# A change to a kernel

A Trainium2 kernel in raw Bass. Each change is traced through the code before it is run; then its result is given, and at the end why.

## The inputs

From the reference program:

~~~python
kernel_name = 'mk_vit_tower_cls_d1_tok_img2048_r4_435e9f'
~~~

The reference program's inputs, by name, type and shape:

~~~text
x: float32 [8, 256, 64, 2]
cls_tok: float32 [1, 1, 512]
L0_tok_log_dt: float32 [256]
L0_tok_B_ri: float32 [256, 64, 2]
L0_tok_inv_A_real: float32 [256, 64]
L0_tok_A_imag: float32 [256, 64]
L0_attn_Wq: float32 [512, 512]
L0_attn_bq: float32 [512]
L0_attn_Wk: float32 [512, 512]
L0_attn_bk: float32 [512]
L0_attn_Wv: float32 [512, 512]
L0_attn_bv: float32 [512]
L0_attn_Wo: float32 [512, 512]
L0_attn_bo: float32 [512]
L0_attn_spiral_weight: float32 [16]
L0_attn_helix_rotation: float32 [512]
L0_ffn_router_w: float32 [512, 8]
L0_ffn_router_b: float32 [8]
L0_ffn_expert_w: float32 [8, 512, 512]
L0_ffn_expert_b: float32 [8, 512]
L0_ffn_out_w: float32 [512, 512]
L0_ffn_out_b: float32 [512]
~~~

## The kernel

This version passes the check below. Parts that the changes do not touch are left out, as marked.

~~~python
from contextlib import ExitStack
import concourse.bass as bass
from concourse import mybir
F32 = mybir.dt.float32
F32R = mybir.dt.float32r
ALU = mybir.AluOpType
ACT = mybir.ActivationFunctionType
AX_X = mybir.AxisListType.X
P = 128
BANK = 512
EPS = 1e-5
TWO_PI_HI = 6.28125
TWO_PI_LO = 0.0019353071795864769
PI_SAFE = 3.1415925
ROUND_MAGIC = 12582912.0
def vit_tower_kernel(nc, x, cls_tok, log_dt, B_ri, inv_A_real, A_imag, Wq, bq, Wk, bk, Wv, bv, Wo, bo,
                     spiral, rot, router_w, router_b, expert_w, expert_b, out_w, out_b, out):
    NB, NH_SSM, NS, _ = x.shape
    D = Wq.shape[0]
    NHEAD = spiral.shape[0]
    DH = D // NHEAD
    NE = router_w.shape[1]
    KC = D // P
    HPC = P // DH
    HALVES = NH_SSM // P
    BODY = HALVES * P
    KEYS = BODY + 1
    KPAD = KEYS + 1
    S2 = 2 * NS
    NA = 8
    NBP = D // NA
    NLOW = NBP // 2
    PIECE = 8
    TILES = NB * HALVES
# ... lines 35 to 42 stand in the diff
        def sem(name):
            return whole.enter_context(nc.semaphore(name))
        ps = whole.enter_context(nc.psum_tensor("ps", [P, 8, BANK], F32))
        ident = sb(whole, "ident", [P, P])
        tok = sb(whole, "tok", [P, TILES + 1, D])
        attn = ExitStack()
        wqT_hi = sb(attn, "wqT_hi", [P, KC, D], F32R)
        wqT_lo = sb(attn, "wqT_lo", [P, KC, D], F32R)
        wkT_hi = sb(attn, "wkT_hi", [P, KC, D], F32R)
# ... lines 52 to 73 left out
        ring = sb(mk, "ring", [P, 2, 2, PIECE, 2, NS])
# ... lines 75 to 81 left out
        at = attn
# ... lines 83 to 105 left out
        negmax = sb(at, "negmax", [P, 4, HALVES])
        rowsum = sb(at, "rowsum", [P, 4, HALVES])
        rrec = sb(at, "rrec", [P, 4, HALVES])
        cstat = sb(at, "cstat", [NHEAD, 4])
        lnst = sb(at, "lnst", [P, HALVES, 6])
        lnmv = sb(at, "lnmv", [P, HALVES, 2])
        lnr = sb(at, "lnr", [P, 2, HALVES])
        mhalf = sb(at, "mhalf", [P, HALVES])
# ... lines 114 to 119 stand in the diff
        late.close()
        setup = ExitStack()
        w_raw2 = sb(setup, "w_raw2", [P, 2, KC, D])
        mask = sb(setup, "mask", [P, KC, P])
        vblk = sb(setup, "vblk", [P, KC, 32])
        bo_row = sb(setup, "bo_row", [1, D])
# ... lines 126 to 129 left out
        ffn = whole
        with ExitStack() as as_loaded:
            ew = sb(as_loaded, "ew", [P, NE, KC, D])
            rw = sb(as_loaded, "rw", [P, KC, NE])
# ... lines 134 to 162 stand in the diff
                  "d_par d_coef d_pow d_rl d_up d_lp d_wlo d_so d_rot d_ln d_x d_loT d_loqk d_max d_rc d_norm "
                  "d_scm d_scn d_ptc d_tck d_ot d_res d_qb d_wvlo d_vb d_u d_fin "
# ... lines 165 to 176 stand in the diff
        def _(sp):
            whole.enter_context(nc.allow_non_contiguous_dma(reason="a few hundred words of parameters"))
            sp.dma_start(ldt[:, :], log_dt.rearrange("(f p) -> p f", p=P)).then_inc(s["ld_par"], 16)
            sp.dma_start(iar[:, :, :], inv_A_real.rearrange("(f p) n -> p f n", p=P)).then_inc(s["ld_par"], 16)
            sp.dma_start(aim[:, :, :], A_imag.rearrange("(f p) n -> p f n", p=P)).then_inc(s["ld_par"], 16)
            sp.dma_start(b_in[:, :, :, :], B_ri.rearrange("(f p) n r -> p f n r", p=P)).then_inc(s["ld_par"], 16)
            sp.dma_start(x_in[:, :, :, :], x[:, 0:P].rearrange("c p n r -> p c n r")).then_inc(s["ld_x0"], 16)
            sp.dma_start(rcol[:, 0, :], rot.rearrange("(k p) -> p k", p=P)).then_inc(s["ld_rot"], 16)
# ... lines 185 to 188 left out
            sp.dma_start(q_bias[:, :], bq.rearrange("(k p) -> p k", p=P)).then_inc(s["ld_rot"], 16)
            sp.dma_start(k_bias[:, :], bk.rearrange("(k p) -> p k", p=P)).then_inc(s["ld_rot"], 16)
            sp.dma_start(w_raw[:, 0, :, :], Wq.rearrange("(o p) i -> p o i", p=P)).then_inc(s["ld_w0"], 16)
            sp.dma_start(w_raw[:, 1, :, :], Wk.rearrange("(o p) i -> p o i", p=P)).then_inc(s["ld_w1"], 16)
            sp.dma_start(bv_col[:, :], bv.rearrange("(k p) -> p k", p=P)).then_inc(s["ld_rot"], 16)
# ... lines 194 to 197 left out
            for hf in range(HALVES):
                for hb in range(NHB):
                    n = hf * NHB + hb
                    sp.wait_ge(s["a_so"], n + 1)
                    sp.dma_start(tok_dram[hf, :, hb * HB:(hb + 1) * HB, :],
                                 so[:, n % 2, :].rearrange("r (h b) -> r h b", h=HB)).then_inc(s_row[n % 2], 16)
                for row in s_row:
                    sp.wait_ge(row, 16 * NHB // 2 * (hf + 1))
                for hp in range(2):
                    for c in range(NB):
                        r0 = hp * 64 + c * NA
                        sp.dma_start(
                            tok[hp * 64:hp * 64 + 64, c * HALVES + hf, :].rearrange("h (a b) -> h a b", a=NA),
                            tok_dram[hf, r0:r0 + NA, :, :].rearrange("a h b -> h a b")).then_inc(s["m_tok"], 16)
            sp.wait_ge(s["t_mm"], HALVES * NHB)
            sp.wait_ge(s["m_tok"], 16 * 2 * NB * HALVES)
            sp.dma_start(w_raw2[:, 0, :, :], Wv.rearrange("(o p) i -> p o i", p=P)).then_inc(s["ld_wv"], 16)
            sp.dma_start(w_raw2[:, 1, :, :], Wo.rearrange("(o p) i -> p o i", p=P)).then_inc(s["ld_wv"], 16)
            sp.dma_start(bo_row[:, :], bo.rearrange("(a d) -> a d", a=1)).then_inc(s["ld_bo"], 16)
# ... lines 217 to 222 stand in the diff
            sp.wait_ge(s["d_fin"], 1)
            sp.dma_start(rw[:, :, :], router_w.rearrange("(k p) e -> p k e", p=P)
                         ).then_inc(s["ld_router"], 16)
            sp.dma_start(rb[:, :], router_b.rearrange("(a n) -> a n", a=1).broadcast_to([P, NE])
                         ).then_inc(s["ld_router"], 16)
            sp.dma_start(ob[:, :], out_b.rearrange("(a n) -> a n", a=1).broadcast_to([P, D])).then_inc(s["ld_bias"], 16)
            sp.dma_start(eb[:, :, :].rearrange("p e d -> p (e d)"),
                         expert_b.rearrange("e d -> (e d)").rearrange("(a n) -> a n", a=1).broadcast_to([P, NE * D])
# ... lines 231 to 237 stand in the diff
                    st = t % 2
                    sp.dma_start(out[t // 2, 1 + st * P:1 + st * P + P, :], tok[:, t, :]).then_inc(s["m_out"], 16)
                else:
                    sp.dma_start(out[:, 0, :], tok[0:NB, CLS, :]).then_inc(s["m_out"], 16)
            sp.wait_ge(s["m_out"], (TILES + 1) * 16)
        @block.gpsimd
        def _(pool):
            pool.memset(tok[:, CLS, :], 0.0).then_inc(s["c_cls"], 1)
            nc.gpsimd.memset(ident[:, :], 0.0).then_inc(s["c_ident"], 1)
            pool.wait_ge(s["c_ident"], 1)
            nc.gpsimd.affine_select(out=ident[:, :], in_=ident[:, :], compare_op=ALU.not_equal, fill=1.0, base=0,
                                    pattern=[[-1, P]], channel_multiplier=1).then_inc(s["c_ident"], 1)
            for hf in range(HALVES):
# ... lines 251 to 258 left out
                base = 6 * hf
# ... lines 260 to 262 left out
                pool.wait_ge(s["p_pow"], base + 2)
                pool.tensor_tensor(cr, cr, ctmp[:, :, :], ALU.subtract).then_inc(s["p_pow"], 1)
                pool.wait_ge(s["p_pow"], base + 3)
                pool.tensor_tensor(ctmp[:, :, :], xi, gr, ALU.mult).then_inc(s["p_pow"], 1)
                pool.tensor_tensor(cim, xr, gi, ALU.mult).then_inc(s["p_pow"], 1)
                pool.wait_ge(s["p_pow"], base + 5)
                pool.tensor_tensor(cim, cim, ctmp[:, :, :], ALU.add).then_inc(s["p_pow"], 1)
                pool.wait_ge(s["p_pow"], base + 6)
                pool.tensor_copy(ctmp[:, 0, 0:1], ident[:, 0:1]).then_inc(s["p_coef"], 1)
            pool.wait_ge(s["t_mm"], HALVES * NHB)
# ... lines 273 to 278 stand in the diff
            pool.memset(pclsT[:, :], 0.0).then_inc(s["c_fix"], 1)
            pool.memset(pccT[:, :], 0.0).then_inc(s["c_fix"], 1)
            pool.memset(e16[:, :], 0.0).then_inc(s["c_fix"], 1)
            pool.memset(u_sb[:, :], 0.0).then_inc(s["c_fix"], 1)
            pool.wait_ge(s["c_fix"], 6)
            pool.affine_select(out=mask[:, :, :], in_=mask[:, :, :], compare_op=ALU.is_ge, fill=0.0, base=0,
                               pattern=[[P, KC], [-DH, P]], channel_multiplier=1).then_inc(s["p_mask"], 1)
            for t, n in ((pclsT, BODY), (pccT, P)):
                pool.affine_select(out=t[:, :], in_=t[:, :], compare_op=ALU.not_equal, fill=1.0, base=-NHEAD,
                                   pattern=[[0, n]], channel_multiplier=1).then_inc(s["c_ones"], 1)
            pool.memset(e16[:, NHEAD:NHEAD + 1], 1.0).then_inc(s["c_ones"], 1)
            pool.wait_ge(s["p_mask"], 1)
            pool.affine_select(out=mask[:, :, :], in_=mask[:, :, :], compare_op=ALU.is_ge, fill=0.0, base=DH - 1,
                               pattern=[[-P, KC], [DH, P]], channel_multiplier=-1).then_inc(s["c_mask"], 1)
            def ln_pow(n):
                pool.wait_ge(s["d_ln"], n * 5 + 5)
                pool.tensor_tensor(lnr[:, 1, :], lnr[:, 0, :], mhalf[:, :], ALU.pow).then_inc(s["p_pow"], 1)
# ... lines 296 to 328 left out
            body(0, True, False)
            with pool.Fori(1, NB - 1) as c:
                body(c, False, False)
# ... lines 332 to 346 stand in the diff
            act.activation(prm[:, 0, :, :], iar[:, :, :], ACT.Exp).then_inc(s["a_exp"], 1)
            act.activation(dt2[:, 0, :], ldt[:, :], ACT.Exp).then_inc(s["a_exp"], 1)
            act.wait_ge(s["d_rot"], 2)
            act.activation(k_scale[:, :], rcol[:, 2, :], ACT.Sin).then_inc(s["a_sin"], 1)
            act.activation(rcol[:, 0, :], rcol[:, 3, :], ACT.Sin).then_inc(s["a_sin"], 1)
            def w_scale(raw, scale):
                for o in range(KC):
                    act.activation(raw[:, o, :], raw[:, o, :], ACT.Copy, scale=scale[:, o:o + 1]
                                   ).then_inc(s["a_wsc"], 1)
            def w_hi(dst, sem_hi, sem_t, n, bank0):
                for ic in range(KC):
                    act.wait_ge(s[sem_t], n * KC + ic + 1)
                    act.activation(dst[:, ic, :], ps[:, bank0 + ic, :], ACT.Copy).then_inc(s[sem_hi], 1)
# ... lines 360 to 366 left out
            def turned(n, dst, col):
# ... lines 368 to 370 left out
            for hf in range(HALVES):
                base = hf * 32
# ... lines 373 to 396 left out
            def hi_qk(c, m, first=False):
                ci, bank = m // 2, 6 + m % 2
                act.wait_ge(s["t_qk"], c * 2 * KC + m + 1)
                if m % 2 == 0:
                    for j in range(HPC):
                        rows = slice(j * DH, (j + 1) * DH)
                        e = act.activation(q_hi[rows, ci * HPC + j, :], ps[rows, bank, 0:BODY], ACT.Identity,
                                           bias=q_bias[rows, ci:ci + 1])
                    if first:
                        e = act.activation(qcls_hi[:, ci, :], ps[:, bank, BODY:KPAD], ACT.Identity,
                                           bias=q_bias[:, ci:ci + 1])
# ... lines 408 to 415 left out
            def exp_unit(c, j):
                act.wait_ge(s["d_max"], c * NHEAD + j + 1)
                for st in range(HALVES):
                    e = act.activation(prb[:, j % 4, st, 0:KEYS], ps[:, 2 * (j % 2) + st, 0:KEYS], ACT.Exp,
                                       bias=negmax[:, j % 4, st:st + 1], accum_out=rowsum[:, j % 4, st:st + 1])
# ... lines 421 to 431 left out
            def body(c, first, last):
                for j in range(NHEAD):
# ... lines 434 to 463 left out
                    if j == 1:
                        act.wait_ge(s["d_scm"], c + 1)
                        act.activation(pc[:, 0:KEYS], ps[0:NHEAD, 6, 0:KEYS], ACT.Exp, bias=cstat[:, 0:1],
                                       accum_out=cstat[:, 1:2]).then_inc(s["a_expc"], 1)
# ... lines 468 to 472 left out
            with act.Fori(1, NB - 1) as c:
# ... lines 474 to 476 left out
            keep_pt(last, NHEAD - 2)
            keep_pt(last, NHEAD - 1)
            hi_ot(last, 3)
# ... lines 480 to 524 stand in the diff
            def link(ins):
                n_par[0] += 1
                ins.then_inc(s["d_par"], 1)
                dve.wait_ge(s["d_par"], n_par[0])
            dve.wait_ge(s["ld_rot"], 16 * (4 + HPC))
            for i, (dst, shift) in enumerate(((2, 0.0), (3, 0.25))):
                t = prm[:, 7, 0, i * 16:i * 16 + KC]
                link(dve.tensor_scalar(t, rcol[:, 0, :], 1.0 / (TWO_PI_HI + TWO_PI_LO), shift, ALU.mult, ALU.add))
# ... lines 533 to 581 left out
            def step(ins):
                n_pow[0] += 1
                ins.then_inc(s["d_pow"], 1)
                dve.wait_ge(s["d_pow"], n_pow[0])
# ... lines 586 to 673 left out
            def lo_qk(c, m, first=False):
                ci, bank = m // 2, 6 + m % 2
# ... lines 676 to 679 left out
                if m % 2 == 0:
                    for j in range(HPC):
                        rows, h = slice(j * DH, (j + 1) * DH), ci * HPC + j
# ... lines 683 to 709 left out
            def top(c, j):
                dve.wait_ge(s["t_s"], c * NHEAD + j + 1)
                dve.tensor_reduce(negmax[:, j % 4, :], ps[:, 2 * (j % 2):2 * (j % 2) + 2, 0:KEYS], AX_X, ALU.max,
                                  negate=True).then_inc(s["d_max"], 1)
# ... lines 714 to 809 left out
            dve.tensor_tensor(oc_lo[:, :, 0:NB], ocls[:, :, :], oc_hi[:, :, 0:NB].bitcast(F32), ALU.subtract
                              ).then_inc(s["d_qb"], 1)
            residual(last, 0, 6)
            residual(last, 1, 7)
# ... lines 814 to 924 stand in the diff
            def w_turn(raw, sem_t, bank0):
                for ic in range(KC):
                    for o in range(KC):
                        mm = pe.transpose(ps[:, bank0 + ic, o * P:(o + 1) * P], raw[:, o, ic * P:(ic + 1) * P], ident[:, :])
# ... lines 929 to 934 left out
            def turn(n, parts):
                if n >= 4:
                    pe.wait_ge(s["a_tr"], n - 3)
                for k, part in enumerate(parts):
                    for q in range(4):
                        mm = pe.matmul(ps[:, n % 4, q * P:(q + 1) * P], part(q), ident[:, :], is_transpose=True,
                                       start=(k == 0 and q == 0), stop=(k == len(parts) - 1 and q == 3),
                                       skip_group_check=True)
                mm.then_inc(s["t_tr"], 1)
            for hf in range(HALVES):
                base = hf * 32
# ... lines 946 to 960 left out
                for hb in range(NHB):
# ... lines 962 to 964 left out
                    for i in range(HB):
                        for hp in range(2):
                            h = hp * 64 + hb * HB + i
                            bank = 4 + 2 * (n % 2) + i // 8
# ... lines 969 to 972 left out
            def split3(out_ap, lhs, rhs, start, stop, skip=False):
                (lh, ll), (rh, rl) = lhs, rhs
                for i, (a, b) in enumerate(((lh, rh), (ll, rh), (lh, rl))):
                    mm = pe.matmul(out_ap, a, b, start=start and i == 0, stop=stop and i == 2, skip_group_check=skip)
                return mm
# ... lines 978 to 1170 left out
            pe.matmul(ps[:, 6, :], pccT[:, :], u_sb[:, :], start=True, stop=False)
            for ic in range(KC):
                mm = split3(ps[:, 6, :], (oc_hi[:, ic, :], oc_lo[:, ic, :]), (woT_hi[:, ic, :], woT_lo[:, ic, :]),
# ... lines 1174 to 1229 stand in the diff
        'L0_ffn_expert_w', 'L0_ffn_expert_b', 'L0_ffn_out_w', 'L0_ffn_out_b']
_OUTS = [((8, 257, 512), 'float32')]
def kernel(**inputs):
# ... lines 1233 to 1249 left out
~~~

## The check

Each version is built for the chip and then run in the instruction-level simulator with its race detector on. The run must end, and the outputs must be finite and agree with the reference within bounds. A version can fail by a data race, a semaphore race, a deadlock, NaN or inf, wrong values, a read of memory that it has not written, or a refusal by the build. The simulator fills memory that was never written with NaN and refuses most reads of bytes that still belong to an earlier tile.

## Change 1, to the kernel above

~~~diff
--- before.py
+++ after.py
@@ -35,8 +35,15 @@
     CLS = TILES
     HB = 16
     NHB = P // 2 // HB
+    SEL = 2
+    NT = TILES + 1
+    COLS = NT * SEL
+    SLOTS = (SEL * NB * KEYS + NE * (P - 1)) // P
+    LOOPED = NT // 2
+    assert SLOTS % 4 == 0 and NT % 2 == 1
     QK_SLOT = {j: () for j in range(NHEAD)} | {9: (0,), 10: (1,), 11: (2,), 12: (3,), 13: (4,), 14: (5,), 15: (6, 7)}
     assert S2 == P and NBP * NA == D and NB * NA == 64 and HALVES == 2 and DH == 32
+    CHOSEN_STEP, ROUTE_STEPS = 11, 46
     with ExitStack() as whole:
         def sb(scope, name, shape, dt=F32):
             return scope.enter_context(nc.sbuf_tensor(name, shape, dt))
@@ -114,6 +121,7 @@
         ones = sb(at, "ones", [P, HALVES, HPC])
         qblk_hi = sb(at, "qblk_hi", [P, KC, P], F32R)
         qblk_lo = sb(at, "qblk_lo", [P, KC, P], F32R)
+        zero_row = sb(at, "zero_row", [P, D])
         late = ExitStack()
         prb = sb(late, "prb", [P, 4, HALVES, KPAD])
         pts = sb(late, "pts", [P, 8, HALVES, KPAD])
@@ -134,29 +142,43 @@
         ew_lo = sb(ffn, "ew_lo", [P, NE, KC, D], F32R)
         rw_lo = sb(ffn, "rw_lo", [P, KC, NE], F32R)
         ew_hi = sb(ffn, "ew_hi", [P, NE, KC, D], F32R)
-        ow = sb(ffn, "ow", [P, KC, D])
         rw_hi = sb(ffn, "rw_hi", [P, KC, NE], F32R)
         eb = sb(ffn, "eb", [P, NE, D])
         ob = sb(ffn, "ob", [P, D])
         rb = sb(ffn, "rb", [P, NE])
-        iota = sb(ffn, "iota", [P, NE])
-        xn = sb(ffn, "xn", [P, D])
-        xnT_hi = sb(ffn, "xnT_hi", [P, KC, P], F32R)
-        xnT_lo = sb(ffn, "xnT_lo", [P, KC, P], F32R)
-        act_out = sb(ffn, "act_out", [P, 2, D])
-        comb = sb(ffn, "comb", [P, D])
-        combT = sb(ffn, "combT", [P, KC, P])
-        st2 = sb(ffn, "st2", [P, 6])
-        mv2 = sb(ffn, "mv2", [P, 2])
-        rs2 = sb(ffn, "rs2", [P, 2])
-        mh2 = sb(ffn, "mh2", [P, 1])
-        lg = sb(ffn, "lg", [P, NE])
-        probs = sb(ffn, "probs", [P, NE])
-        rstat = sb(ffn, "rstat", [P, 4])
-        top8 = sb(ffn, "top8", [P, 8])
-        idx8 = sb(ffn, "idx8", [P, 8], mybir.dt.uint32)
-        idxf = sb(ffn, "idxf", [P, 2])
-        gates = sb(ffn, "gates", [P, 2, NE])
+        rows = sb(ffn, "rows", [P, 4, D])
+        mean_var = sb(ffn, "mean_var", [P, NT, 2])
+        rstd = sb(ffn, "rstd", [P, NT])
+        gates = sb(ffn, "gates", [P, NT, SEL])
+        slot_of = sb(ffn, "slot_of", [P, COLS], mybir.dt.uint32)
+        expert_of = sb(ffn, "expert_of", [P, SLOTS], mybir.dt.int32)
+        with ExitStack() as at_end:
+            combT = sb(at_end, "combT", [P, 2, KC, P])
+            comb = sb(at_end, "comb", [P, D])
+        xnT_hi = sb(ffn, "xnT_hi", [P, 2, KC, P], F32R)
+        xnT_lo = sb(ffn, "xnT_lo", [P, 2, KC, P], F32R)
+        with ExitStack() as at_end:
+            ow = sb(at_end, "ow", [P, KC, D])
+        rt = ffn
+        before = sb(rt, "before", [P, P])
+        all_one = sb(rt, "all_one", [P, P])
+        iota_e = sb(rt, "iota_e", [P, NE])
+        iota_s = sb(rt, "iota_s", [P, SLOTS])
+        valid = sb(rt, "valid", [P, 1])
+        spare = sb(rt, "spare", [P, SEL])
+        mh2 = sb(rt, "mh2", [P, NT])
+        st2 = sb(rt, "st2", [P, NT, 6])
+        probs = sb(rt, "probs", [P, NT, NE])
+        rsum = sb(rt, "rsum", [P, 3, NT])
+        top8 = sb(rt, "top8", [P, NT, 8])
+        idx8 = sb(rt, "idx8", [P, NT, 8], mybir.dt.uint32)
+        idxf = sb(rt, "idxf", [P, NT, SEL])
+        chosen = sb(rt, "chosen", [P, COLS, NE])
+        cum = sb(rt, "cum", [P, 2, COLS, NE])
+        cnt = sb(rt, "cnt", [P, NE])
+        tile0 = sb(rt, "tile0", [P, NE + 1])
+        slotf = sb(rt, "slotf", [P, COLS])
+        reached = sb(rt, "reached", [P, SLOTS, NE])
         s = {}
         for n in ("c_cls c_zero ld_par ld_x0 ld_x1 ld_w0 ld_w1 ld_cls ld_rot ld_wv ld_bo c_ident c_ones c_fix c_mask "
                   "a_exp a_sin a_wsc a_whi a_tr a_so a_expc a_v a_hiT a_hiqk a_exps a_pt a_ot a_wvhi a_fin "
@@ -165,12 +187,26 @@
                   "p_coef p_pow p_pc p_ptc p_mask "
                   "t_w t_tr t_mm t_x t_qk t_v t_sc t_tc t_op t_s t_tp t_tck t_pv t_wv t_vb t_u t_fin "
                   "m_tok m_out "
-                  "ld_router ld_bias ld_outw p_const p_rstd p_outb d_ln2 d_xn d_rwlo d_loxn d_route d_gate d_ewlo d_pre d_comb d_out "
-                  "a_rwhi a_hixn a_rexp a_ewhi a_gelu a_combT t_xn t_router t_expert t_comb t_out").split():
+                  "ld_router ld_bias ld_outw p_const p_rstd p_outb d_ln2 d_xn d_rwlo d_loxn d_route d_ewlo d_xs d_pre d_comb d_out "
+                  "d_gcomb d_loxs a_hixs a_y t_xs t_y "
+                  "a_rwhi a_hixn a_route a_ewhi a_combT t_xn t_router t_rank t_comb t_out p_zero ld_zero").split():
             s[n] = sem(n)
+        sent = [sem(f"sent{i}") for i in range(4)]
+        ld_xs = [sem(f"ld_xs{i}") for i in range(2)]
+        st_y = [sem(f"st_y{i}") for i in range(2)]
+        got_y = [sem(f"got_y{i}") for i in range(2)]
         ld_ew = [sem(f"ld_ew{e}") for e in range(NE)]
         s_row = [sem(f"m_row{i}") for i in range(2)]
         tok_dram = nc.dram_tensor("tok_dram", [HALVES, P, 64, NBP], F32).ap()
+        x_slots = nc.dram_tensor("x_slots", [(SLOTS + SEL) * P, D], F32).ap()
+        y_slots = nc.dram_tensor("y_slots", [(SLOTS + SEL) * P, D], F32).ap()
+        def tiles_in_pairs(engine, step):
+            step(0, 0, True)
+            step(1, 1, True)
+            with engine.Fori(1, LOOPED) as pair:
+                step(2 * pair, 0, False)
+                step(2 * pair + 1, 1, False)
+            step(NT - 1, 0, False)
         block = whole.enter_context(nc.Block())
         bc = lambda ap, shape: ap.broadcast_to(shape)
         @block.sync
@@ -217,6 +253,11 @@
             def load_expert(e):
                 sp.dma_start(ew[:, e, :, :], expert_w[e].rearrange("(k p) d -> p k d", p=P)
                              ).then_inc(ld_ew[e], 16)
+            sp.wait_ge(s["p_zero"], 1)
+            sp.dma_start(x_slots.rearrange("(i p) d -> p i d", p=P),
+                         zero_row[:, :].unsqueeze(1).broadcast_to([P, SLOTS + SEL, D])).then_inc(s["ld_zero"], 16)
+            sp.dma_start(y_slots[SLOTS * P:, :].rearrange("(i p) d -> p i d", p=P),
+                         zero_row[:, :].unsqueeze(1).broadcast_to([P, SEL, D])).then_inc(s["ld_zero"], 16)
             sp.wait_ge(s["t_qk"], NB * 2 * KC)
             for e in range(NE // 2):
                 load_expert(e)
@@ -231,7 +272,25 @@
                          ).then_inc(s["ld_bias"], 16)
             for e in range(NE // 2, NE):
                 load_expert(e)
+            for i, done in enumerate(sent):
+                sp.wait_ge(done, 16 * SEL * len(range(i, NT, 4)))
             sp.dma_start(ow[:, :, :], out_w.rearrange("(k p) d -> p k d", p=P)).then_inc(s["ld_outw"], 16)
+            def load_slots(i, u, first):
+                if not first:
+                    sp.wait_ge(s["t_xs"], i - 1)
+                sp.dma_start(rows[:, u % 2, :], x_slots.rearrange("(i p) d -> i p d", p=P)[i]).then_inc(ld_xs[u % 2], 16)
+            def store_slots(i, u):
+                sp.wait_ge(s["a_y"], i + 1)
+                sp.dma_start(y_slots.rearrange("(i p) d -> i p d", p=P)[i], rows[:, 2 + u % 2, :]
+                             ).then_inc(st_y[u % 2], 16)
+            load_slots(0, 0, True)
+            load_slots(1, 1, True)
+            with sp.Fori(0, SLOTS // 2 - 1) as k:
+                for u in range(2):
+                    load_slots(2 * k + u + 2, u, False)
+                    store_slots(2 * k + u, u)
+            store_slots(SLOTS - 2, 0)
+            store_slots(SLOTS - 1, 1)
             for t in range(TILES + 1):
                 sp.wait_ge(s["d_out"], t + 1)
                 if t < TILES:
@@ -273,6 +332,7 @@
             pool.wait_ge(s["m_tok"], 16 * 2 * NB * HALVES)
             for part in (q_hi, q_lo):
                 pool.memset(part[:, :, :].bitcast(F32), 0.0).then_inc(s["c_zero"], 1)
+            pool.memset(zero_row[:, :], 0.0).then_inc(s["p_zero"], 1)
             pool.memset(mhalf[:, :], -0.5).then_inc(s["c_ones"], 1)
             pool.memset(ones[:, :, :], 1.0).then_inc(s["c_fix"], 1)
             pool.memset(mask[:, :, :], 1.0).then_inc(s["c_fix"], 1)
@@ -332,15 +392,43 @@
             body(NB - 1, False, True)
             pool.wait_ge(s["d_fin"], 1)
             pool.memset(mh2[:, :], -0.5).then_inc(s["p_const"], 1)
-            pool.iota(iota[:, :], pattern=[[1, NE]], base=0, channel_multiplier=0,
+            for table, step, n in ((iota_e, 1, NE), (iota_s, 1, SLOTS)):
+                pool.iota(table[:, :], pattern=[[step, n]], base=0, channel_multiplier=0,
+                          allow_small_or_imprecise_dtypes=True).then_inc(s["p_const"], 1)
+            pool.iota(spare[:, :], pattern=[[P, SEL]], base=SLOTS * P, channel_multiplier=1,
                       allow_small_or_imprecise_dtypes=True).then_inc(s["p_const"], 1)
-            pool.wait_ge(s["p_const"], 2)
+            for table in (before, all_one, valid):
+                pool.memset(table[:, :], 1.0).then_inc(s["p_const"], 1)
+            pool.wait_ge(s["p_const"], 7)
+            pool.affine_select(out=before[:, :], in_=before[:, :], compare_op=ALU.is_ge, fill=0.0, base=-1,
+                               pattern=[[1, P]], channel_multiplier=-1).then_inc(s["p_const"], 1)
+            pool.affine_select(out=valid[:, :], in_=valid[:, :], compare_op=ALU.is_ge, fill=0.0, base=NB - 1,
+                               pattern=[[0, 1]], channel_multiplier=-1).then_inc(s["p_const"], 1)
+            pool.affine_select(out=spare[:, :], in_=spare[:, :], compare_op=ALU.is_ge, fill=0.0, base=-NB,
+                               pattern=[[0, SEL]], channel_multiplier=1).then_inc(s["p_const"], 1)
+            pool.wait_ge(s["d_ln2"], 2 * NT + 1)
+            pool.tensor_tensor(rstd[:, :], rstd[:, :], mh2[:, :], ALU.pow).then_inc(s["p_rstd"], 1)
+            pool.wait_ge(s["ld_zero"], 32)
+            pool.wait_ge(s["d_route"], ROUTE_STEPS)
+            for t in range(NT):
+                pool.wait_ge(s["d_xs"], t + 1)
+                for k in range(SEL):
+                    pool.indirect_dma_start(
+                        out=x_slots, out_offset=bass.IndirectOffsetOnAxis(ap=slot_of[:, SEL * t + k:SEL * t + k + 1], axis=0),
+                        in_=rows[:, t % 4, :], in_offset=None).then_inc(sent[t % 4], 16)
             pool.wait_ge(s["ld_bias"], 32)
-            with pool.Fori(0, TILES + 1) as t:
-                pool.wait_ge(s["d_ln2"], t * 3 + 3)
-                pool.tensor_tensor(rs2[:, 1:2], rs2[:, 0:1], mh2[:, :], ALU.pow).then_inc(s["p_rstd"], 1)
-                pool.wait_ge(s["d_xn"], t + 1)
+            with pool.Fori(0, NT) as t:
                 pool.tensor_tensor(tok[:, t, :], tok[:, t, :], ob[:, :], ALU.add).then_inc(s["p_outb"], 1)
+            for done in st_y:
+                pool.wait_ge(done, 16 * SLOTS // 2)
+            for t in range(NT):
+                if t >= 2:
+                    pool.wait_ge(s["d_gcomb"], 2 * (t - 1))
+                for k in range(SEL):
+                    pool.indirect_dma_start(
+                        out=rows[:, 2 * (t % 2) + k, :], out_offset=None, in_=y_slots,
+                        in_offset=bass.IndirectOffsetOnAxis(ap=slot_of[:, SEL * t + k:SEL * t + k + 1], axis=0)
+                        ).then_inc(got_y[t % 2], 16)
         @block.scalar
         def _(act):
             act.wait_ge(s["ld_par"], 64)
@@ -480,45 +568,51 @@
             act.wait_ge(s["d_fin"], 1)
             act.wait_ge(s["ld_router"], 32)
             act.activation(rw_hi[:, :, :], rw[:, :, :], ACT.Copy).then_inc(s["a_rwhi"], 1)
-            def hi_xn(t):
-                act.wait_ge(s["t_xn"], t + 1)
-                act.activation(xnT_hi[:, :, :], ps[:, 4, :].rearrange("p (k t) -> p k t", k=KC), ACT.Copy
-                               ).then_inc(s["a_hixn"], 1)
-            def route_exp(t):
-                act.wait_ge(s["d_route"], t * 8 + 2)
-                act.activation(probs[:, :], lg[:, :], ACT.Exp, bias=rstat[:, 0:1], accum_out=rstat[:, 1:2]
-                               ).then_inc(s["a_rexp"], 1)
             def hi_expert(e):
                 act.wait_ge(ld_ew[e], 16)
                 act.activation(ew_hi[:, e, :, :], ew[:, e, :, :], ACT.Copy).then_inc(s["a_ewhi"], 1)
-            def gelu(t, e, first):
-                act.wait_ge(s["d_pre"], t * NE + e + 1)
-                if e >= 2 or not first:
-                    act.wait_ge(s["d_comb"], t * NE + e - 1)
-                act.activation(act_out[:, e % 2, :], ps[:, e % 4, :], ACT.Gelu_apprx_tanh).then_inc(s["a_gelu"], 1)
-            def tile(t, first, last):
-                for e in range(NE):
-                    if first and e < NE // 2:
-                        hi_expert(e + NE // 2)
-                    if e == NE - 1 and not last:
-                        act.wait_ge(s["t_expert"], (t + 1) * NE)
-                        hi_xn(t + 1)
-                    gelu(t, e, first)
+            def hi_turned(turned, bank, u, done):
+                act.activation(xnT_hi[:, u, :, :], ps[:, bank, :].rearrange("p (k t) -> p k t", k=KC), ACT.Copy
+                               ).then_inc(s[done], 1)
+            def hi_xn(t, u, first):
+                act.wait_ge(s["t_xn"], t + 1)
+                if not first:
+                    act.wait_ge(s["t_router"], t - 1)
+                hi_turned("t_xn", 4 + u, u, "a_hixn")
+            tiles_in_pairs(act, hi_xn)
+            act.wait_ge(s["d_route"], 3)
+            act.activation(probs[:, :, :], probs[:, :, :], ACT.Exp).then_inc(s["a_route"], 1)
+            for e in range(NE):
+                hi_expert(e)
+            def hi_xs(i, u, first):
+                act.wait_ge(s["t_xs"], i + 1)
+                if not first:
+                    act.wait_ge(s["t_y"], i - 1)
+                hi_turned("t_xs", 4 + u % 2, u % 2, "a_hixs")
+            def gelu(i, u, first):
+                act.wait_ge(s["d_pre"], i + 1)
+                if not first:
+                    act.wait_ge(st_y[u % 2], 8 * (i - u) )
+                act.activation(rows[:, 2 + u % 2, :], ps[:, u, :], ACT.Gelu_apprx_tanh).then_inc(s["a_y"], 1)
+            hi_xs(0, 0, True)
+            hi_xs(1, 1, True)
+            gelu(0, 0, True)
+            hi_xs(2, 0, False)
+            gelu(1, 1, True)
+            with act.Fori(1, SLOTS // 2 - 1) as k:
+                for u in range(2):
+                    hi_xs(2 * k + u + 1, u + 1, False)
+                    gelu(2 * k + u, u, False)
+            hi_xs(SLOTS - 1, 1, False)
+            gelu(SLOTS - 2, 0, False)
+            gelu(SLOTS - 1, 1, False)
+            def keep_combT(t, u, first):
                 act.wait_ge(s["t_comb"], t + 1)
                 if not first:
-                    act.wait_ge(s["t_out"], t)
-                act.activation(combT[:, :, :], ps[:, 5, :].rearrange("p (k t) -> p k t", k=KC), ACT.Copy
+                    act.wait_ge(s["t_out"], t - 1)
+                act.activation(combT[:, u, :, :], ps[:, 4 + u, :].rearrange("p (k t) -> p k t", k=KC), ACT.Copy
                                ).then_inc(s["a_combT"], 1)
-                if not last:
-                    route_exp(t + 1)
-            hi_xn(0)
-            route_exp(0)
-            for e in range(NE // 2):
-                hi_expert(e)
-            tile(0, True, False)
-            with act.Fori(1, TILES) as t:
-                tile(t, False, False)
-            tile(TILES, False, True)
+            tiles_in_pairs(act, keep_combT)
         @block.vector
         def _(dve):
             n_par = [0]
@@ -814,111 +908,144 @@
             dve.wait_ge(s["t_fin"], 1)
             dve.tensor_tensor(tok[0:NB, CLS, :], ps[0:NB, 6, :], tok[0:NB, CLS, :], ALU.add).then_inc(s["d_fin"], 1)
             dve.wait_ge(s["d_fin"], 1)
-            def stats(t):
-                dve.bn_stats(st2[:, :], tok[:, t, :]).then_inc(s["d_ln2"], 1)
-            def variance(t):
-                dve.bn_aggr(mv2[:, :], st2[:, :]).then_inc(s["d_ln2"], 1)
-                dve.wait_ge(s["d_ln2"], t * 3 + 2)
-                dve.tensor_scalar(rs2[:, 0:1], mv2[:, 1:2], EPS, None, ALU.add).then_inc(s["d_ln2"], 1)
-            def normalise(t):
-                dve.wait_ge(s["p_rstd"], t + 1)
-                dve.tensor_scalar(xn[:, :], tok[:, t, :], mv2[:, 0:1], rs2[:, 1:2], ALU.subtract, ALU.mult
-                                  ).then_inc(s["d_xn"], 1)
-            def lo_xn(t):
-                dve.wait_ge(s["a_hixn"], t + 1)
-                dve.tensor_tensor(xnT_lo[:, :, :], ps[:, 4, :].rearrange("p (k t) -> p k t", k=KC),
-                                  xnT_hi[:, :, :].bitcast(F32), ALU.subtract).then_inc(s["d_loxn"], 1)
-            def residual_out(t):
-                dve.wait_ge(s["t_out"], t + 1)
-                dve.wait_ge(s["p_outb"], t + 1)
-                dve.tensor_tensor(tok[:, t, :], ps[:, 6, :], tok[:, t, :], ALU.add).then_inc(s["d_out"], 1)
-            def route(t, finish):
-                n = t * 8
-                dve.wait_ge(s["t_router"], t + 1)
-                dve.tensor_tensor(lg[:, :], ps[:, 7, 0:NE], rb[:, :], ALU.add).then_inc(s["d_route"], 1)
-                dve.wait_ge(s["d_route"], n + 1)
-                dve.tensor_reduce(rstat[:, 0:1], lg[:, :], AX_X, ALU.max, negate=True).then_inc(s["d_route"], 1)
-                dve.wait_ge(s["a_rexp"], t + 1)
-                dve.reciprocal(rstat[:, 2:3], rstat[:, 1:2]).then_inc(s["d_route"], 1)
-                dve.wait_ge(s["d_route"], n + 3)
-                dve.tensor_scalar(probs[:, :], probs[:, :], rstat[:, 2:3], None, ALU.mult).then_inc(s["d_route"], 1)
-                dve.wait_ge(s["d_route"], n + 4)
-                finish()
-                dve.max(top8[:, :], probs[:, :]).then_inc(s["d_route"], 1)
-                dve.wait_ge(s["d_route"], n + 5)
-                dve.tensor_tensor(rstat[:, 3:4], top8[:, 0:1], top8[:, 1:2], ALU.add).then_inc(s["d_route"], 1)
-                dve.max_index(idx8[:, :], top8[:, :], probs[:, :]).then_inc(s["d_route"], 1)
-                dve.wait_ge(s["d_route"], n + 6)
-                dve.reciprocal(rstat[:, 2:3], rstat[:, 3:4]).then_inc(s["d_route"], 1)
-                dve.wait_ge(s["d_route"], n + 8)
-                g = t * 5
-                dve.tensor_scalar(top8[:, 0:2], top8[:, 0:2], rstat[:, 2:3], None, ALU.mult).then_inc(s["d_gate"], 1)
-                dve.tensor_copy(idxf[:, :], idx8[:, 0:2]).then_inc(s["d_gate"], 1)
-                dve.wait_ge(s["d_gate"], g + 2)
-                for i in range(2):
-                    dve.tensor_scalar(gates[:, i, :], iota[:, :], idxf[:, i:i + 1], top8[:, i:i + 1], ALU.is_equal,
-                                      ALU.mult).then_inc(s["d_gate"], 1)
-                dve.wait_ge(s["d_gate"], g + 4)
-                dve.tensor_tensor(gates[:, 0, :], gates[:, 0, :], gates[:, 1, :], ALU.add).then_inc(s["d_gate"], 1)
-                dve.wait_ge(s["d_gate"], g + 5)
-            def lo_expert(e):
-                dve.wait_ge(s["a_ewhi"], e + 1)
-                dve.tensor_tensor(ew_lo[:, e, :, :], ew[:, e, :, :], ew_hi[:, e, :, :].bitcast(F32), ALU.subtract
-                                  ).then_inc(s["d_ewlo"], 1)
-            def add_bias(t, e):
-                dve.wait_ge(s["t_expert"], t * NE + e + 1)
-                dve.tensor_tensor(ps[:, e % 4, :], ps[:, e % 4, :], eb[:, e, :], ALU.add).then_inc(s["d_pre"], 1)
-            def combine(t, e):
-                dve.wait_ge(s["a_gelu"], t * NE + e + 1)
-                gate = gates[:, 0, e:e + 1]
-                if e == 0:
-                    dve.tensor_scalar(comb[:, :], act_out[:, 0, :], gate, None, ALU.mult).then_inc(s["d_comb"], 1)
-                else:
-                    dve.wait_ge(s["d_comb"], t * NE + e)
-                    dve.scalar_tensor_tensor(out=comb[:, :], in0=act_out[:, e % 2, :], scalar=gate, in1=comb[:, :],
-                                             op0=ALU.mult, op1=ALU.add).then_inc(s["d_comb"], 1)
-            def tile(t, first, last):
-                for e in range(NE):
-                    if first and e < NE // 2:
-                        lo_expert(e + NE // 2)
-                    if e == 1 and not last:
-                        stats(t + 1)
-                        dve.wait_ge(s["d_ln2"], (t + 1) * 3 + 1)
-                    add_bias(t, e)
-                    if e == 1 and not last:
-                        variance(t + 1)
-                    if e == 3 and not last:
-                        normalise(t + 1)
-                    if e >= 1:
-                        if e == 1:
-                            dve.wait_ge(s["t_comb"], t)
-                        combine(t, e - 1)
-                if not last:
-                    lo_xn(t + 1)
-                combine(t, NE - 1)
-                if not last:
-                    route(t + 1, (lambda: residual_out(t - 1)) if not first else
-                          (lambda: dve.memset(idxf[:, :], 0.0)))
-            dve.wait_ge(s["p_const"], 2)
-            stats(0)
-            dve.wait_ge(s["d_ln2"], 1)
-            variance(0)
-            normalise(0)
+            for t in range(NT):
+                dve.bn_stats(st2[:, t, :], tok[:, t, :]).then_inc(s["d_ln2"], 1)
+            dve.wait_ge(s["d_ln2"], NT)
+            for t in range(NT):
+                dve.bn_aggr(mean_var[:, t, :], st2[:, t, :]).then_inc(s["d_ln2"], 1)
+            dve.wait_ge(s["d_ln2"], 2 * NT)
+            dve.tensor_scalar(rstd[:, :], mean_var[:, :, 1], EPS, None, ALU.add).then_inc(s["d_ln2"], 1)
             dve.wait_ge(s["a_rwhi"], 1)
             dve.tensor_tensor(rw_lo[:, :, :], rw[:, :, :], rw_hi[:, :, :].bitcast(F32), ALU.subtract
                               ).then_inc(s["d_rwlo"], 1)
-            lo_xn(0)
+            dve.wait_ge(s["p_rstd"], 1)
+            def normalise(t, buffer, done):
+                dve.tensor_scalar(rows[:, buffer, :], tok[:, t, :], mean_var[:, t, 0:1], rstd[:, bass.ds(t, 1)], ALU.subtract,
+                                  ALU.mult).then_inc(s[done], 1)
+            def lo_turned(bank, u, done):
+                dve.tensor_tensor(xnT_lo[:, u, :, :], ps[:, bank, :].rearrange("p (k t) -> p k t", k=KC),
+                                  xnT_hi[:, u, :, :].bitcast(F32), ALU.subtract).then_inc(s[done], 1)
+            def front(t, u, first):
+                if not first:
+                    dve.wait_ge(s["t_xn"], t - 1)
+                dve.tensor_scalar(rows[:, u, :], tok[:, t, :], mean_var[:, t, 0:1], rstd[:, bass.ds(t, 1)], ALU.subtract,
+                                  ALU.mult).then_inc(s["d_xn"], 1)
+                if not (first and u == 0):
+                    dve.wait_ge(s["a_hixn"], t)
+                    lo_turned(4 + (u + 1) % 2, (u + 1) % 2, "d_loxn")
+            tiles_in_pairs(dve, front)
+            dve.wait_ge(s["a_hixn"], NT)
+            lo_turned(4, 0, "d_loxn")
+            n_route = [0]
+            def then(ins):
+                n_route[0] += 1
+                ins.then_inc(s["d_route"], 1)
+                dve.wait_ge(s["d_route"], n_route[0])
+            per_tile = lambda ap: bc(ap.unsqueeze(2), [P, NT, NE])
+            dve.wait_ge(s["t_router"], NT)
             dve.wait_ge(s["ld_router"], 32)
-            route(0, lambda: None)
-            for e in range(NE // 2):
-                lo_expert(e)
+            dve.wait_ge(s["p_const"], 10)
+            then(dve.tensor_tensor(probs[:, :, :], ps[:, 7, 0:NT * NE].rearrange("p (t e) -> p t e", e=NE),
+                                   bc(rb[:, :].unsqueeze(1), [P, NT, NE]), ALU.add))
+            then(dve.tensor_reduce(rsum[:, 0, :], probs[:, :, :], AX_X, ALU.max))
+            then(dve.tensor_tensor(probs[:, :, :], probs[:, :, :], per_tile(rsum[:, 0, :]), ALU.subtract))
+            dve.wait_ge(s["a_route"], 1)
+            then(dve.tensor_reduce(rsum[:, 1, :], probs[:, :, :], AX_X, ALU.add))
+            then(dve.reciprocal(rsum[:, 2, :], rsum[:, 1, :]))
+            then(dve.tensor_tensor(probs[:, :, :], probs[:, :, :], per_tile(rsum[:, 2, :]), ALU.mult))
+            for t in range(NT):
+                e = dve.max(top8[:, t, :], probs[:, t, :])
+            then(e)
+            for t in range(NT):
+                e = dve.max_index(idx8[:, t, :], top8[:, t, :], probs[:, t, :])
+            then(e)
+            then(dve.tensor_copy(idxf[:, :, :], idx8[:, :, 0:SEL]))
+            then(dve.tensor_tensor(chosen[:, :, :], bc(iota_e[:, :].unsqueeze(1), [P, COLS, NE]),
+                                   bc(idxf[:, :, :].rearrange("p t k -> p (t k)").unsqueeze(2), [P, COLS, NE]),
+                                   ALU.is_equal))
+            last_tile = chosen[:, COLS - SEL:COLS, :]
+            then(dve.tensor_scalar(last_tile, last_tile, valid[:, 0:1], None, ALU.mult))
+            n_chosen = n_route[0]
+            assert n_chosen == CHOSEN_STEP
+            then(dve.tensor_tensor(rsum[:, 0, :], top8[:, :, 0], top8[:, :, 1], ALU.add))
+            then(dve.reciprocal(rsum[:, 1, :], rsum[:, 0, :]))
+            then(dve.tensor_tensor(gates[:, :, :], top8[:, :, 0:SEL], bc(rsum[:, 1, :].unsqueeze(2), [P, NT, SEL]),
+                                   ALU.mult))
+            dve.wait_ge(s["t_rank"], 1)
+            in_column = ps[:, 0, 0:COLS * NE].rearrange("p (c e) -> p c e", e=NE)
+            of_column = ps[:, 1, 0:COLS * NE].rearrange("p (c e) -> p c e", e=NE)
+            then(dve.tensor_copy(cum[:, 0, :, :], of_column))
+            level, a = 1, 0
+            while level < COLS:
+                then(dve.tensor_copy(cum[:, 1 - a, 0:level, :], cum[:, a, 0:level, :]))
+                then(dve.tensor_tensor(cum[:, 1 - a, level:, :], cum[:, a, level:, :], cum[:, a, 0:COLS - level, :],
+                                       ALU.add))
+                level, a = 2 * level, 1 - a
+            then(dve.tensor_scalar(cnt[:, :], cum[:, a, COLS - 1, :], P / 2 - 0.5, 1.0 / P, ALU.add, ALU.mult))
+            then(dve.tensor_scalar(cnt[:, :], cnt[:, :], ROUND_MAGIC, ROUND_MAGIC, ALU.add, ALU.subtract))
+            then(dve.memset(tile0[:, 0:1], 0.0))
+            for e in range(NE):
+                then(dve.tensor_tensor(tile0[:, e + 1:e + 2], tile0[:, e:e + 1], cnt[:, e:e + 1], ALU.add))
+            total, z = cum[:, a, :, :], cum[:, 1 - a, :, :]
+            then(dve.tensor_tensor(z, total, of_column, ALU.subtract))
+            then(dve.tensor_tensor(z, z, in_column, ALU.add))
+            then(dve.tensor_scalar(cnt[:, :], tile0[:, 0:NE], float(P), None, ALU.mult))
+            then(dve.tensor_tensor(z, z, bc(cnt[:, :].unsqueeze(1), [P, COLS, NE]), ALU.add))
+            then(dve.tensor_tensor(z, z, chosen[:, :, :], ALU.mult))
+            then(dve.tensor_reduce(slotf[:, :], z, AX_X, ALU.add))
+            then(dve.tensor_tensor(slotf[:, COLS - SEL:COLS], slotf[:, COLS - SEL:COLS], spare[:, :], ALU.add))
+            then(dve.tensor_copy(slot_of[:, :], slotf[:, :]))
+            assert n_route[0] == ROUTE_STEPS, n_route[0]
+            then(dve.tensor_tensor(reached[:, :, 0:NE - 1], bc(iota_s[:, :].unsqueeze(2), [P, SLOTS, NE - 1]),
+                                   bc(tile0[:, 1:NE].unsqueeze(1), [P, SLOTS, NE - 1]), ALU.is_ge))
+            then(dve.tensor_reduce(iota_s[:, :], reached[:, :, 0:NE - 1], AX_X, ALU.add))
+            then(dve.tensor_copy(expert_of[:, :], iota_s[:, :]))
+            for t in range(NT):
+                if t >= 4:
+                    dve.wait_ge(sent[t % 4], 16 * SEL * (t // 4))
+                else:
+                    dve.wait_ge(s["t_xn"], NT)
+                dve.tensor_scalar(rows[:, t % 4, :], tok[:, t, :], mean_var[:, t, 0:1], rstd[:, bass.ds(t, 1)], ALU.subtract,
+                                  ALU.mult).then_inc(s["d_xs"], 1)
+                if t >= 2 and t % 2 == 0:
+                    e = t // 2 - 1
+                    dve.wait_ge(s["a_ewhi"], e + 1)
+                    dve.tensor_tensor(ew_lo[:, e, :, :], ew[:, e, :, :], ew_hi[:, e, :, :].bitcast(F32), ALU.subtract
+                                      ).then_inc(s["d_ewlo"], 1)
+            def lo_xs(i, u):
+                dve.wait_ge(s["a_hixs"], i + 1)
+                lo_turned(4 + u % 2, u % 2, "d_loxs")
+            def add_bias(i, u):
+                e = dve.value_load(expert_of[0:1, bass.ds(i, 1)], min_val=0, max_val=NE - 1)
+                dve.wait_ge(s["t_y"], i + 1)
+                dve.tensor_tensor(ps[:, u, :], ps[:, u, :], eb[:, e, :], ALU.add).then_inc(s["d_pre"], 1)
             dve.wait_ge(s["ld_bias"], 32)
-            tile(0, True, False)
-            with dve.Fori(1, TILES) as t:
-                tile(t, False, False)
-            tile(TILES, False, True)
-            residual_out(TILES - 1)
-            residual_out(TILES)
+            lo_xs(0, 0)
+            with dve.Fori(0, SLOTS // 2 - 1) as k:
+                for u in range(2):
+                    lo_xs(2 * k + u + 1, u + 1)
+                    add_bias(2 * k + u, u)
+            lo_xs(SLOTS - 1, 1)
+            add_bias(SLOTS - 2, 0)
+            add_bias(SLOTS - 1, 1)
+            def combine(t, u, first):
+                dve.wait_ge(got_y[u], 16 * (t - u) + 32)
+                if not (first and u == 0):
+                    dve.wait_ge(s["t_comb"], t)
+                dve.tensor_scalar(comb[:, :], rows[:, 2 * u, :], gates[:, t, 0:1], None, ALU.mult
+                                  ).then_inc(s["d_gcomb"], 1)
+                dve.wait_ge(s["d_gcomb"], 2 * t + 1)
+                dve.scalar_tensor_tensor(out=comb[:, :], in0=rows[:, 2 * u + 1, :], scalar=gates[:, t, 1:2],
+                                         in1=comb[:, :], op0=ALU.mult, op1=ALU.add).then_inc(s["d_gcomb"], 1)
+                if not first:
+                    residual_out(t - 2, u)
+            def residual_out(t, u):
+                dve.wait_ge(s["t_out"], t + 1)
+                dve.tensor_tensor(tok[:, t, :], ps[:, 6 + u, :], tok[:, t, :], ALU.add).then_inc(s["d_out"], 1)
+            dve.wait_ge(s["p_outb"], NT)
+            tiles_in_pairs(dve, combine)
+            residual_out(NT - 2, 1)
+            residual_out(NT - 1, 0)
         @block.tensor
         def _(pe):
             pe.wait_ge(s["c_ident"], 2)
@@ -1174,56 +1301,68 @@
                             False, ic == KC - 1)
             mm.then_inc(s["t_fin"], 1)
             pe.wait_ge(s["d_fin"], 1)
-            def turn_xn(t):
-                pe.wait_ge(s["d_xn"], t + 1)
+            def turn(src, bank):
                 for k in range(KC):
-                    mm = pe.transpose(ps[:, 4, k * P:(k + 1) * P], xn[:, k * P:(k + 1) * P], ident[:, :])
-                mm.then_inc(s["t_xn"], 1)
-            def router(t):
+                    mm = pe.transpose(ps[:, bank, k * P:(k + 1) * P], src[:, k * P:(k + 1) * P], ident[:, :])
+                return mm
+            def route(t, u):
                 pe.wait_ge(s["d_loxn"], t + 1)
                 for k in range(KC):
-                    mm = split3(ps[:, 7, 0:NE], (xnT_hi[:, k, :], xnT_lo[:, k, :]), (rw_hi[:, k, :], rw_lo[:, k, :]),
-                                k == 0, k == KC - 1)
+                    mm = split3(ps[:, 7, bass.ds(t * NE, NE)], (xnT_hi[:, u, k, :], xnT_lo[:, u, k, :]),
+                                (rw_hi[:, k, :], rw_lo[:, k, :]), k == 0, k == KC - 1)
                 mm.then_inc(s["t_router"], 1)
-            def expert(t, e, first):
-                if first:
-                    pe.wait_ge(s["d_ewlo"], e + 1)
-                if e >= 4 or not first:
-                    pe.wait_ge(s["a_gelu"], t * NE + e - 3)
+            def front(t, u, first):
+                pe.wait_ge(s["d_xn"], t + 1)
+                turn(rows[:, u], 4 + u).then_inc(s["t_xn"], 1)
+                if not (first and u == 0):
+                    route(t - 1, (u + 1) % 2)
+            pe.wait_ge(s["d_rwlo"], 1)
+            tiles_in_pairs(pe, front)
+            route(NT - 1, 0)
+            pe.wait_ge(s["d_route"], CHOSEN_STEP)
+            flat = chosen[:, :, :].rearrange("p c e -> p (c e)")
+            pe.matmul(ps[:, 0, 0:COLS * NE], before[:, :], flat, start=True, stop=True)
+            pe.matmul(ps[:, 1, 0:COLS * NE], all_one[:, :], flat, start=True, stop=True).then_inc(s["t_rank"], 1)
+            def turn_xs(i, u):
+                pe.wait_ge(ld_xs[u % 2], 8 * (i - u % 2) + 16)
+                turn(rows[:, u % 2], 4 + u % 2).then_inc(s["t_xs"], 1)
+            def expert(i, u, first):
+                e = pe.value_load(expert_of[0:1, bass.ds(i, 1)], min_val=0, max_val=NE - 1)
+                pe.wait_ge(s["d_loxs"], i + 1)
+                if not first:
+                    pe.wait_ge(s["a_y"], i - 1)
                 for k in range(KC):
-                    mm = split3(ps[:, e % 4, :], (xnT_hi[:, k, :], xnT_lo[:, k, :]),
+                    mm = split3(ps[:, u, :], (xnT_hi[:, u, k, :], xnT_lo[:, u, k, :]),
                                 (ew_hi[:, e, k, :], ew_lo[:, e, k, :]), k == 0, k == KC - 1)
-                mm.then_inc(s["t_expert"], 1)
-            def turn_comb(t):
-                pe.wait_ge(s["d_comb"], (t + 1) * NE)
-                for k in range(KC):
-                    mm = pe.transpose(ps[:, 5, k * P:(k + 1) * P], comb[:, k * P:(k + 1) * P], ident[:, :])
-                mm.then_inc(s["t_comb"], 1)
-            def project_out(t):
+                mm.then_inc(s["t_y"], 1)
+            pe.wait_ge(s["d_route"], ROUTE_STEPS + 3)
+            pe.wait_ge(s["d_ewlo"], NE)
+            turn_xs(0, 0)
+            turn_xs(1, 1)
+            expert(0, 0, True)
+            turn_xs(2, 0)
+            expert(1, 1, True)
+            with pe.Fori(1, SLOTS // 2 - 1) as k:
+                for u in range(2):
+                    turn_xs(2 * k + u + 1, u + 1)
+                    expert(2 * k + u, u, False)
+            turn_xs(SLOTS - 1, 1)
+            expert(SLOTS - 2, 0, False)
+            expert(SLOTS - 1, 1, False)
+            def project_out(t, u):
                 pe.wait_ge(s["a_combT"], t + 1)
                 for k in range(KC):
-                    mm = pe.matmul(ps[:, 6, :], combT[:, k, :], ow[:, k, :], start=(k == 0), stop=(k == KC - 1))
+                    mm = pe.matmul(ps[:, 6 + u, :], combT[:, u, k, :], ow[:, k, :], start=(k == 0), stop=(k == KC - 1))
                 mm.then_inc(s["t_out"], 1)
-            def tile(t, first, last):
-                for e in range(NE):
-                    if e == NE - 2 and not last:
-                        turn_xn(t + 1)
-                    expert(t, e, first)
-                if not first:
-                    project_out(t - 1)
-                if not last:
-                    router(t + 1)
-                turn_comb(t)
-            turn_xn(0)
-            pe.wait_ge(s["d_rwlo"], 1)
-            router(0)
-            tile(0, True, False)
+            def back(t, u, first):
+                pe.wait_ge(s["d_gcomb"], 2 * t + 2)
+                turn(comb, 4 + u).then_inc(s["t_comb"], 1)
+                if not (first and u == 0):
+                    project_out(t - 1, (u + 1) % 2)
             pe.wait_ge(s["ld_outw"], 16)
-            with pe.Fori(1, TILES) as t:
-                tile(t, False, False)
-            tile(TILES, False, True)
-            pe.wait_ge(s["d_out"], TILES)
-            project_out(TILES)
+            tiles_in_pairs(pe, back)
+            pe.wait_ge(s["d_out"], NT - 2)
+            project_out(NT - 1, 0)
 _INS = ['x', 'cls_tok', 'L0_tok_log_dt', 'L0_tok_B_ri', 'L0_tok_inv_A_real', 'L0_tok_A_imag', 'L0_attn_Wq',
         'L0_attn_bq', 'L0_attn_Wk', 'L0_attn_bk', 'L0_attn_Wv', 'L0_attn_bv', 'L0_attn_Wo', 'L0_attn_bo',
         'L0_attn_spiral_weight', 'L0_attn_helix_rotation', 'L0_ffn_router_w', 'L0_ffn_router_b',
~~~

### Trace

1. The hunks in order.
 - Constants: SEL=2, NT, COLS, SLOTS, LOOPED and two step counts.
 - `zero_row` joins the attention scope.
 - The ffn tensors are replaced: `rows`, routing tables, double-buffered `xnT_*`, and `combT`/`comb`/`ow` as overlays.
 - Semaphores are added, with DRAM `x_slots` and `y_slots` and the helper `tiles_in_pairs`.
 - SP gains a zero-fill of the slots, slot loads and slot stores.
 - Pool gains the memset of `zero_row`, tables, scatters and gathers.
 - ACT, DVE and PE get new front, routing, expert and back phases on banks 0, 1, 4 to 7.

2. Numbers. The output shape gives NB=8, D=512. TILES=16, NT=17, COLS=34. `ew_lo` is made at t=2,4,..,16, so eight times, and NE=8. SLOTS=(2*8*257+8*127)//128=5128//128=40, a multiple of 4, and NT is odd. COLS*NE=272 and NT*NE=136 columns both fit a 512-column bank.

3. Space for ffn, in bytes, from `ident` 512 and `tok` 34816 = 35328. `ew`/`ew_lo` end at 100864, `rw_lo` 100992, `ew_hi` 166528, `rw_hi` 166656, `eb` 183040, `ob` 185088, `rb` 185120, `rows` 193312. The small tables reach 193948, `xnT_hi` 198044, `xnT_lo` 202140. The `rt` tables add 8424: 210564. Padding each to 32 bytes adds under 300. The Trainium skill's SBUF page leaves about 208 KiB, 212992, so ffn fits. The attention total cannot be formed, since lines 52 to 105 are left out.

4. Does `ROUTE_STEPS` agree? Through `last_tile`: 3+3+1+1+1+1+1=11, which is CHOSEN_STEP. Gates to 14, the first `cum` copy 15, six levels (1,2,4,8,16,32) of two to 27, `cnt` 29, memset 30, eight `tile0` adds 38, then eight more: 46. Both asserts hold, and PE's `ROUTE_STEPS + 3` covers `expert_of`.

5. Routing values. `before[p,i]` keeps i-p-1>=0, an exclusive rank. `cnt`=(c+63.5)/128 rounded: c=0 gives 0, 1 gives 1, 128 gives 1, 129 gives 2, a ceiling. Slot = earlier columns + rank + 128*tile0. Invalid CLS rows have `chosen` zero and get `spare` = 5120+p+128k, inside 42*128 rows. `p_const` reaches 1+2+1+3=7, then 10, as waited. These values come out right.

6. Front loop. DVE `front(t)` rewrites `rows[u]` after `t_xn`>=t-1. PE turns tile t into bank 4+u after `route(t-2)`, which waited `d_loxn`. ACT waits `t_router`>=t-1 before reusing `xnT_hi[u]`. Trips 0, 1, 2..15, 16 match on all three engines. Bank 7 holds one complete group at a time, so the clearing of bits by each start hurts no open group.

7. Scatter. `rows[t%4]` waits for `sent[t%4]` at 32*(t//4): t=4 needs 32, t=16 needs 128. Only full totals of both DMAs are awaited. SP waits 160 for i=0 and 128 for the others before loading `ow` over `rt` and before any `x_slots` load. The last `rt` readers precede `d_xs`, which precedes `sent`. Ordered.

8. Expert loop. PE: turns 0,1, expert 0, turn 2, expert 1, then for k=1: turn 3, expert 2, turn 4, expert 3; k=18 ends at turn 38, expert 37; then 39, 38, 39. Turn 3 writes bank 5 after expert 1 saw `d_loxs`>=2. Expert 2 writes bank 0 after `a_y`>=1. `gelu(i,u)` waits `st_y` 8*(i-u): i=2 gives 16, i=39 gives 304=19*16. SP's load 3 follows store 0, which needs only gelu 0, so no cycle appears. `ld_xs[0]` at i=38 wants 320 = 20 loads. Each semaphore has one DMA in flight.

9. Back loop. Gathers for t wait `d_gcomb` 2(t-1), so combine t-2 is done; `got_y` at t=16 wants 288 = nine pairs. `project_out(t)` into bank 6+u follows combine t+1, whose queue predecessor on DVE is `residual_out(t-2)`. The last waits `d_out`>=15, residual 14. `comb` waits `t_comb`. `comb` and `combT` overlay the `xnT` bytes, last read by experts finished before `st_y` fills. Pool's `tok` add follows `d_xs`=17 and DVE waits `p_outb`. All closed.

10. `zero_row`. Pool writes it and raises `p_zero`; SP waits `p_zero`, then issues two DMAs that read it, the first writing 42*128 rows of 2 KiB, about 11 MB. Who waits until that read ends? The only line is Pool's `pool.wait_ge(s["ld_zero"], 32)`, after `p_rstd` and before the scatters. `ld_zero` is a new name, so no left-out line can wait on it.

11. Are its bytes reused earlier? It sits in the attention scope. The scope's closing is in a left-out line, but ffn needs almost all of SBUF from 35328 on, so ffn must lie over attention's bytes. `zero_row` comes after the four q/k weight tensors (32768 bytes, to 68096) and many more, before `late`; its exact offset is not printed. Ffn candidates there are written without `ld_zero`: `ew` by SP after `d_fin`; `ew_hi` by ACT after `d_route` 3 and `ld_ew`; `eb` and `ob` by SP after `d_fin`; `rows` by DVE; `xnT_*` by ACT and DVE; `before`, `all_one`, `iota_e`, `iota_s`, `valid`, `spare` and `mh2` by Pool after `d_fin`, ahead of its own `ld_zero` wait; the other `rt` tables first by DVE.

12. Does another chain close it? `d_fin` comes from attention, which uses neither slots nor `zero_row`. The later expert loads are on SP's queue behind the zero-fill, and ACT waits for `ld_ew`. The Trainium skill's DMA page says completion is not FIFO per issuing engine, and that only the completion semaphore orders, so `ld_ew` says nothing about `ld_zero`. Attention is long, so in time the fill probably ends well before; that is timing, not an order.

13. Weighing. Routing, slots and the three pipelines close on their waits. The one open place is the DMA read of `zero_row` against the later write of the same bytes by an ffn tensor, most likely `ew_hi`. A race detector that follows semaphores should report it; one that takes queue order as completion order would let it by. The forecast is a data race, with a pass as the alternative.

Verdict before the run: it fails with a data race (chance of passing: 42 in 100).

### Result

The version passed the check.

## Why change 1 passed

A near version failed with a data race:

~~~text
RaceCondition: Single-core race (core 0)
WRITE(x_slots) without proper synchronization with prior op WRITE(x_slots) that updates sent0 to 144, but this WRITE only waited on sent0 >= 128. Both are SDMA packets (numbered per (queue, engine) ring, over the whole run, in the order their producers registered them): prior is packet #32 on SWDGE queue 0 (qPoolDynamic) engine 0; current is packet #33 on SWDGE queue 0 (qPoolDynamic) engine 0: same ring (engine 0), but no packet from #32 up to (not including) #33 carries DMB or WB, and a bit on the later packet itself orders nothing before it. Remedy: DMB or WB on the earlier packet (or one be [cut]
[cut]
~~~

From that version to this one:

~~~diff
--- before.py
+++ after.py
@@ -166,5 +166,5 @@
         iota_s = sb(rt, "iota_s", [P, SLOTS])
         valid = sb(rt, "valid", [P, 1])
-        spare = sb(rt, "spare", [P, 1])
+        spare = sb(rt, "spare", [P, SEL])
         mh2 = sb(rt, "mh2", [P, NT])
         st2 = sb(rt, "st2", [P, NT, 6])
@@ -199,6 +199,6 @@
         s_row = [sem(f"m_row{i}") for i in range(2)]
         tok_dram = nc.dram_tensor("tok_dram", [HALVES, P, 64, NBP], F32).ap()
-        x_slots = nc.dram_tensor("x_slots", [(SLOTS + 1) * P, D], F32).ap()
-        y_slots = nc.dram_tensor("y_slots", [(SLOTS + 1) * P, D], F32).ap()
+        x_slots = nc.dram_tensor("x_slots", [(SLOTS + SEL) * P, D], F32).ap()
+        y_slots = nc.dram_tensor("y_slots", [(SLOTS + SEL) * P, D], F32).ap()
         def tiles_in_pairs(engine, step):
             step(0, 0, True)
@@ -256,6 +256,7 @@
             sp.wait_ge(s["p_zero"], 1)
             sp.dma_start(x_slots.rearrange("(i p) d -> p i d", p=P),
-                         zero_row[:, :].unsqueeze(1).broadcast_to([P, SLOTS + 1, D])).then_inc(s["ld_zero"], 16)
-            sp.dma_start(y_slots[SLOTS * P:, :], zero_row[:, :]).then_inc(s["ld_zero"], 16)
+                         zero_row[:, :].unsqueeze(1).broadcast_to([P, SLOTS + SEL, D])).then_inc(s["ld_zero"], 16)
+            sp.dma_start(y_slots[SLOTS * P:, :].rearrange("(i p) d -> p i d", p=P),
+                         zero_row[:, :].unsqueeze(1).broadcast_to([P, SEL, D])).then_inc(s["ld_zero"], 16)
             sp.wait_ge(s["t_qk"], NB * 2 * KC)
             for e in range(NE // 2):
@@ -395,5 +396,5 @@
                 pool.iota(table[:, :], pattern=[[step, n]], base=0, channel_multiplier=0,
                           allow_small_or_imprecise_dtypes=True).then_inc(s["p_const"], 1)
-            pool.iota(spare[:, :], pattern=[[0, 1]], base=SLOTS * P, channel_multiplier=1,
+            pool.iota(spare[:, :], pattern=[[P, SEL]], base=SLOTS * P, channel_multiplier=1,
                       allow_small_or_imprecise_dtypes=True).then_inc(s["p_const"], 1)
             for table in (before, all_one, valid):
@@ -405,5 +406,5 @@
                                pattern=[[0, 1]], channel_multiplier=-1).then_inc(s["p_const"], 1)
             pool.affine_select(out=spare[:, :], in_=spare[:, :], compare_op=ALU.is_ge, fill=0.0, base=-NB,
-                               pattern=[[0, 1]], channel_multiplier=1).then_inc(s["p_const"], 1)
+                               pattern=[[0, SEL]], channel_multiplier=1).then_inc(s["p_const"], 1)
             pool.wait_ge(s["d_ln2"], 2 * NT + 1)
             pool.tensor_tensor(rstd[:, :], rstd[:, :], mh2[:, :], ALU.pow).then_inc(s["p_rstd"], 1)
@@ -993,5 +994,5 @@
             then(dve.tensor_tensor(z, z, chosen[:, :, :], ALU.mult))
             then(dve.tensor_reduce(slotf[:, :], z, AX_X, ALU.add))
-            then(dve.tensor_scalar(slotf[:, COLS - SEL:COLS], slotf[:, COLS - SEL:COLS], spare[:, 0:1], None, ALU.add))
+            then(dve.tensor_tensor(slotf[:, COLS - SEL:COLS], slotf[:, COLS - SEL:COLS], spare[:, :], ALU.add))
             then(dve.tensor_copy(slot_of[:, :], slotf[:, :]))
             assert n_route[0] == ROUTE_STEPS, n_route[0]
~~~

The easiest place to break was the last tile's unused rows. Rows 8 to 127 of the CLS tile have `chosen` zeroed by `valid`, so their slots come from `spare` alone. Two scatters (k=0, k=1) go out back to back with no wait between them.

In the near version `spare` was `[P, 1]`, added to both columns, so both scatters named the same rows, 5120+p. The message fits: tiles 0, 4, 8 and 12 bring `sent0` to 128, tile 16's k=0 scatter takes it to 144, and the k=1 scatter "only waited on sent0 >= 128". The two writes are that pair: only tile 16's k=0 scatter brings `sent0` from 128 to 144, and only its k=1 scatter comes after it.

Here `pattern=[[P, SEL]]` and the add of `spare[:, :]` set k=1 128 rows further on, and `(SLOTS + SEL) * P` makes room. Elsewhere slots differ by expert, earlier columns and exclusive rank.

The rule comes from the message: same ring order without DMB or WB does not order two writes. The DMA page agrees. On a chip (not run) the near pair would write identical data into rows that `load_slots` never reads.

The trace in hindsight. Steps 12 and 13 went wrong; step 11 is true, and step 10's "The only line is" holds only for waits on `ld_zero` itself. Step 12 said "`ld_ew` says nothing about `ld_zero`", taking "not FIFO per issuing engine" to cover reads. `zero_row` is only the DMA's source. The DMA page says that when a later descriptor on one queue of one engine completes, an earlier one has finished reading. The fill and `load_expert` both have 128 partitions outermost, so both use 16 rings: a full `ld_ew` closes ACT's `ew_hi`. DVE's `rows` sits behind `a_rwhi`, hence `ld_router`, in the same way. `zero_row`'s offset is not printed, so which tensor overlays it stays open; the run reported no race there, and the passing version has no such fault as far as the checker sees.

Step 5 computed `spare` = 5120+p+128k but checked only bounds, and step 7 checked reuse of `rows` and of the `rt` bytes and SP's waits on `sent`; neither asked whether the two unordered scatters share destination rows.

To carry over. Where indirect scatters go out with no wait between them, check that their destination rows are disjoint, padding rows included. When a DMA's source is reused, check whether a later full completion on the same rings already proves the read finished.
